# Router logits of the first two token blocks moved into the projection stage, with a PSUM accumulator shared by the projection and expert stages

A Trainium2 kernel in raw Bass, reviewed for correctness before it was run.

## The reference

~~~python
import numpy as np
import jax
import jax.numpy as jnp
def _softmax(x, axis=-1):
    return jax.nn.softmax(x, axis=axis)
def _gelu(x):
    return jax.nn.gelu(x, approximate=True)
def _silu(x):
    return jax.nn.silu(x)
def _sigmoid(x):
    return jax.nn.sigmoid(x)
def _layernorm(x, axis=-1, eps=1e-05):
    m = jnp.mean(x, axis=axis, keepdims=True)
    v = jnp.var(x, axis=axis, keepdims=True)
    return (x - m) / jnp.sqrt(v + eps)
def _scatter_add(tgt, idx, src, axis=0):
    return tgt.at[idx].add(src)
def _segment_sum(src, seg, n):
    return jax.ops.segment_sum(src, seg, n)
kernel_name = 'mk_sandwich_d1_jaxref_r4_a9de32'
def setup_inputs(seed: int=0):
    np.random.seed(seed)
    _w = jnp.asarray
    def _L0_attn_setup():
        import jax, jax.numpy as jnp
        import numpy as np
        B, S, D, H = (2, 512, 512, 16)
        HD = D // H
        SCALE = 1.0 / np.sqrt(D).astype(np.float32)
        key = jax.random.key(seed)
        k1, k2, k3 = jax.random.split(key, 3)
        x = jax.random.normal(k1, (B, S, D), dtype=jnp.float32)
        W_qkv = jax.random.normal(k2, (3 * D, D), dtype=jnp.float32) * (1.0 / np.sqrt(D))
        W_proj = jax.random.normal(k3, (D, D), dtype=jnp.float32) * (1.0 / np.sqrt(D))
        return {'x': x, 'W_qkv': W_qkv, 'W_proj': W_proj}
    _L0_attn_in = _L0_attn_setup()
    def _L0_ffn_setup():
        import jax, jax.numpy as jnp
        import numpy as np
        B, S, D = (2, 512, 512)
        MOE_D = 352
        E = 16
        K = 6
        ALPHA = 0.001
        def _moe_forward(x, gate_w, w_gate, w_up, w_down):
            b, s, d = x.shape
            T = b * s
            h = x.reshape(T, d)
            logits = h @ gate_w.T
            scores = jax.nn.softmax(logits.astype(jnp.float32), axis=-1)
            topk_w, topk_idx = jax.lax.top_k(scores, K)
            cw = jnp.zeros((T, E), jnp.float32)
            cw = cw.at[jnp.arange(T)[:, None], topk_idx].add(topk_w)
            y = jnp.zeros((T, d), x.dtype)
            for e in range(E):
                g = h @ w_gate[e].T
                u = h @ w_up[e].T
                out = jax.nn.silu(g) * u @ w_down[e].T
                y = y + cw[:, e:e + 1].astype(x.dtype) * out
            counts = jnp.sum(jax.nn.one_hot(topk_idx.reshape(b, s * K), E, dtype=jnp.float32), axis=1)
            ce = counts * (E / (s * K))
            scores_bse = scores.reshape(b, s, E)
            aux = jnp.mean(jnp.sum(ce * scores_bse.mean(axis=1), axis=1)) * ALPHA
            return (y.reshape(b, s, d), aux)
        key = jax.random.key(seed)
        ks = jax.random.split(key, 5)
        sd = 1.0 / np.sqrt(D)
        sm = 1.0 / np.sqrt(MOE_D)
        return {'x': jax.random.normal(ks[0], (B, S, D), jnp.float32), 'gate_w': jax.random.normal(ks[1], (E, D), jnp.float32) * sd, 'w_gate': jax.random.normal(ks[2], (E, MOE_D, D), jnp.float32) * sd, 'w_up': jax.random.normal(ks[3], (E, MOE_D, D), jnp.float32) * sd, 'w_down': jax.random.normal(ks[4], (E, D, MOE_D), jnp.float32) * sm}
    _L0_ffn_in = _L0_ffn_setup()
    _d = {'L0_attn_x': _L0_attn_in['x'], 'L0_attn_W_qkv': _L0_attn_in['W_qkv'], 'L0_attn_W_proj': _L0_attn_in['W_proj'], 'L0_ffn_gate_w': _L0_ffn_in['gate_w'], 'L0_ffn_w_gate': _L0_ffn_in['w_gate'], 'L0_ffn_w_up': _L0_ffn_in['w_up'], 'L0_ffn_w_down': _L0_ffn_in['w_down']}
    _x0 = _d['L0_attn_x']
    _d['L0_attn_x'] = jax.random.normal(jax.random.fold_in(jax.random.key(seed), 1), (1, 2048, 512), dtype=_x0.dtype)
    del _x0
    return _d
def reference(L0_attn_x, L0_attn_W_qkv, L0_attn_W_proj, L0_ffn_gate_w, L0_ffn_w_gate, L0_ffn_w_up, L0_ffn_w_down):
    def _L0_attn_ref(x, W_qkv, W_proj):
        import jax, jax.numpy as jnp
        import numpy as np
        B, S, D, H = (2, 512, 512, 16)
        HD = D // H
        SCALE = 1.0 / np.sqrt(D).astype(np.float32)
        b, s, d = x.shape
        qkv = x @ W_qkv.T
        q, k, v = jnp.split(qkv, 3, axis=-1)
        q = q.reshape(b, s, H, HD).transpose(0, 2, 1, 3)
        k = k.reshape(b, s, H, HD).transpose(0, 2, 1, 3)
        v = v.reshape(b, s, H, HD).transpose(0, 2, 1, 3)
        attn = jnp.einsum('bhqd,bhkd->bhqk', q, k) * SCALE
        causal = jnp.tril(jnp.ones((s, s), dtype=bool))
        attn = jnp.where(causal[None, None], attn, -jnp.inf)
        probs = jax.nn.softmax(attn, axis=-1)
        out = jnp.einsum('bhqk,bhkd->bhqd', probs, v)
        out = out.transpose(0, 2, 1, 3).reshape(b, s, d)
        return out @ W_proj.T
    def _L0_ffn_ref(x, gate_w, w_gate, w_up, w_down):
        import jax, jax.numpy as jnp
        import numpy as np
        B, S, D = (2, 512, 512)
        MOE_D = 352
        E = 16
        K = 6
        ALPHA = 0.001
        def _moe_forward(x, gate_w, w_gate, w_up, w_down):
            b, s, d = x.shape
            T = b * s
            h = x.reshape(T, d)
            logits = h @ gate_w.T
            scores = jax.nn.softmax(logits.astype(jnp.float32), axis=-1)
            topk_w, topk_idx = jax.lax.top_k(scores, K)
            cw = jnp.zeros((T, E), jnp.float32)
            cw = cw.at[jnp.arange(T)[:, None], topk_idx].add(topk_w)
            y = jnp.zeros((T, d), x.dtype)
            for e in range(E):
                g = h @ w_gate[e].T
                u = h @ w_up[e].T
                out = jax.nn.silu(g) * u @ w_down[e].T
                y = y + cw[:, e:e + 1].astype(x.dtype) * out
            counts = jnp.sum(jax.nn.one_hot(topk_idx.reshape(b, s * K), E, dtype=jnp.float32), axis=1)
            ce = counts * (E / (s * K))
            scores_bse = scores.reshape(b, s, E)
            aux = jnp.mean(jnp.sum(ce * scores_bse.mean(axis=1), axis=1)) * ALPHA
            return (y.reshape(b, s, d), aux)
        y, _aux = _moe_forward(x, gate_w, w_gate, w_up, w_down)
        return y
    x = L0_attn_x
    x = x + _layernorm(_L0_attn_ref(_layernorm(x, axis=-1), L0_attn_W_qkv, L0_attn_W_proj), axis=-1)
    x = x + _layernorm(_L0_ffn_ref(_layernorm(x, axis=-1), L0_ffn_gate_w, L0_ffn_w_gate, L0_ffn_w_up, L0_ffn_w_down), axis=-1)
    return x
_drawn_inputs = setup_inputs
def setup_inputs(seed=0):
    import zlib
    import numpy as np
    out = dict(_drawn_inputs(seed))
    spreads = {}
    factors = {}
    for name, (base, spread) in spreads.items():
        noise = np.random.default_rng([zlib.crc32(name.encode()), seed]).standard_normal(out[name].shape)
        drawn = base * np.exp(spread * noise) if base else spread * noise
        out[name] = jnp.asarray(drawn.astype(out[name].dtype))
    for name, factor in factors.items():
        out[name] = (out[name] * factor).astype(out[name].dtype)
    return out
~~~

## The kernel before

This version passed the check below.

Parts that the change does not touch are left out, as marked.

~~~python
from contextlib import ExitStack
import numpy as np
import concourse.bass as bass
from concourse import mybir
F32 = mybir.dt.float32
F32R = mybir.dt.float32r
ALU = mybir.AluOpType
ACT = mybir.ActivationFunctionType
AX_X = mybir.AxisListType.X
P = 128
T, D, H = 2048, 512, 16
HD = D // H
E, F, TOPK = 16, 352, 6
KC = D // P
NT = T // P
NB = 512
NTB = T // NB
EPS = 1e-5
SCALE = float(1.0 / np.sqrt(D))
MASKED = -1e30
LOWEST = -3e38
VW = 2 * HD + 1
PIECE = 256
VPIECES = D // PIECE
QK_PIECES = 2 * D // PIECE
PIECE_UNITS = PIECE // P * NTB
CHUNKS = E * F // P
PAIRS = CHUNKS // 2
SPLITS = 6
GROUP = 32
NGROUPS = E * F // GROUP
GPE = F // GROUP
# ... lines 33 to 45 left out
def one(ap, t):
    return ap[bass.ds(t, 1)].rearrange("a p d -> (a p) d")
def three_passes(nc, out, pairs, chunks, part=None):
    for c in part or range(chunks):
        a_hi, a_lo, b_hi, b_lo = pairs(c)
# ... lines 51 to 68 left out
def stage_embed_qkv(nc, x_dram, wqkv_dram, rows, v_all, ident, ln_consts, qk_dram, multi, head0_landed, parked, masks):
    with ExitStack() as ctx:
        sb = lambda n, s, d: ctx.enter_context(nc.sbuf_tensor(n, s, d))
        pb = lambda n, s: ctx.enter_context(nc.psum_tensor(n, s, F32))
        sem = lambda n: ctx.enter_context(nc.semaphore(n))
# ... lines 74 to 102 left out
        def slot_of(q):
            return (VPIECES + q) % 3
        def qk_units(eng, unit, before=lambda n: None):
            for q in range(QK_PIECES):
                for f in range(PIECE // P):
# ... lines 108 to 117 left out
        def _(sp):
            for s in range(4):
                sp.dma_start(x_in[:, s, :], x_dram[s]).then_inc(x_landed[s], 16)
                if s < VPIECES:
                    cols = slice(2 * D + s * PIECE, 2 * D + (s + 1) * PIECE)
                    sp.dma_start(w_raw[:, :, cols], wqkv_dram[:, :, cols]).then_inc(wv_landed[s], 16)
            def tile(t, k):
                if inside(t, 4, NT):
# ... lines 126 to 128 left out
                toks = bass.ds(t * P, P)
                sp.dma_start(f32(xT_hi[:, :, toks]), f32(xt_hi[:, k % 2])).then_inc(xT_copied[k % 2], 16)
                sp.dma_start(f32(xT_lo[:, :, toks]), f32(xt_lo[:, k % 2])).then_inc(xT_copied[k % 2], 16)
                if isinstance(t, int) and t == 3:
                    sp.dma_start(w_raw[:, :, 0:2 * D], wqkv_dram[:, :, 0:2 * D]).then_inc(wqk_landed, 16)
            stepped(sp, 4, 2, 4, NT, tile)
            def park(n, k, q, f, tb):
# ... lines 136 to 263 left out
        def _(pe):
# ... lines 265 to 286 left out
            def unit(n, k, q, f, tb):
                if isinstance(n, int) and n == 0:
                    for slot in range(2):
                        pe.wait_ge(xT_copied[slot], 32 * NT // 2)
                pe.wait_ge(wqk_lo_done, KC + q)
                if not isinstance(n, int) or n >= 2:
                    pe.wait_ge(unit_lo_done, n - 1)
                cols, toks = slice(f * P, (f + 1) * P), bass.ds(tb * NB, NB)
                three_passes(nc, qp[:, k, :],
                             lambda c: (w_hi[:, slot_of(q), c, cols], w_lo[:, slot_of(q), c, cols],
                                        xT_hi[:, c, toks], xT_lo[:, c, toks]), KC).then_inc(unit_ready, 1)
            qk_units(pe, unit)
S_TILES = [(j, kp, 2 * P * max(0, kp - 2 * j)) for j in range(NTB) for kp in range(2 * j + 2)]
NS = len(S_TILES)
J_FIRST = [next(t for t, s in enumerate(S_TILES) if s[0] == j) for j in range(NTB)]
J_LAST = [max(t for t, s in enumerate(S_TILES) if s[0] == j) for j in range(NTB)]
LAG = 4
RING = 5
PIECES = [(qb, kb) for qb in range(NT) for kb in range(qb // 4 + 1)]
NPC = len(PIECES)
QA = 12
NPC_A = sum(1 for qb, _ in PIECES if qb < QA)
PIECES_AT = (0, 0, 0, 0, 2, 2, 3, 3, 4, 1, 1, 3, 3, 3, 3, 2, 3, 2, 3, 2)
PIECES_AT_A = next(t for t in range(NS) if sum(PIECES_AT[:t]) >= NPC_A)
assert sum(PIECES_AT) == NPC and NS == len(PIECES_AT) and NS % RING == 0
SHARED_AT = {3: "max_b", 5: 3, 9: 0, 13: 1, 15: "max_a", 17: 2}
KQ_LOADS = 6
FW = VW + 1
HI_DVE, HI_DVE_LAST = {0, 2, 3, 9, 18}, {1, 2, 3, 5, 7, 8, 9, 11, 13, 15, 17, 19}
LO_POOL, LO_POOL_LAST = set(range(NS)) - {0, 7, 15, 18}, {0, 4, 8, 10, 11, 12, 14, 16, 18}
FIRST_AT = (0, 1, 2)
# ... lines 318 to 331 left out
def stage_attention(nc, rows, v_all, ident, qk_dram, multi, head0_landed, parked, masks, flat, wproj_dram, wgate_dram,
                    wproj_landed):
    with ExitStack() as ctx:
        sb = lambda n, s, d: ctx.enter_context(nc.sbuf_tensor(n, s, d))
        pb = lambda n, s: ctx.enter_context(nc.psum_tensor(n, s, F32))
        sem = lambda n: ctx.enter_context(nc.semaphore(n))
        K_ROWS, ROW_MAX = 3 * HD, 3 * HD
# ... lines 339 to 562 left out
        def _(pe):
# ... lines 564 to 575 left out
            def turn_maxima(h, part):
                tiles, done = (slice(0, QA), row_max_a) if part == "a" else (slice(QA, NT), row_max_b)
                pe.wait_ge(done, h + 1)
                nc.tensor.transpose(shared[0:tiles.stop - tiles.start, 0:P], row_max[:, tiles], ident[:]
# ... lines 580 to 586 left out
            def times_v(h, p, t, parts=(0, 1)):
# ... lines 588 to 590 left out
                for part in parts:
                    (wait_hi, wait_lo)[part](pe, h, t)
                    for b in range(2):
                        cols = slice(c0 + (P if b and kp >= 2 * j else 0), NB)
                        last = nc.tensor.matmul(op[0:VW, cols], vs[p][:, 2 * kp + b, :],
                                                (prob_hi, prob_lo)[part][:, t % RING, b, cols],
# ... lines 597 to 618 left out
            def head(h, p, visit, first, last):
                for t, (j, kp, c0) in enumerate(S_TILES):
# ... lines 621 to 635 left out
                    for part, ahead in ((0, pieces[:1]), (1, pieces[1:2])):
                        for n in ahead:
                            piece(h + 1, 1 - p, n)
                        if t >= LAG:
                            times_v(h, p, t - LAG, (part,))
                        elif not first:
                            times_v(h - 1, 1 - p, NS - LAG + t, (part,))
                    for n in pieces[2:]:
# ... lines 644 to 665 left out
                        turn_maxima(h + 1, "a")
                    if what == 2:
                        if last:
                            pe.wait_ge(out_read, h * NTB + 2)
                        else:
                            pe.wait_ge(max_a_out, h + 2)
                        turn_out(h * NTB + 2, 2)
            heads(pe, head)
            for t in range(NS - LAG, NS):
                times_v(H - 1, (H - 1) % 2, t)
            pe.wait_ge(out_read, H * NTB - 1)
            turn_out(H * NTB - 1, NTB - 1)
def stage_project(nc, x_dram, w_landed, w_proj, w_gate, wexp_dram, rows, ident, ln_consts, h_hi, h_lo, x1_dram,
                  x1, wg_hi, wg_lo, wexp_raw, wexp_hi, wexp_lo, x1_stored, h_copied):
    with ExitStack() as ctx:
        sb = lambda n, s, d: ctx.enter_context(nc.sbuf_tensor(n, s, d))
        pb = lambda n, s: ctx.enter_context(nc.psum_tensor(n, s, F32))
        sem = lambda n: ctx.enter_context(nc.semaphore(n))
        w_hi = sb("p_w_hi", [P, KC, D], F32R)
        w_lo = sb("p_w_lo", [P, KC, D], F32R)
        a_in = sb("a_in", [P, 2, D], F32)
        at_hi = sb("at_hi", [P, 2, KC, P], F32R)
        at_lo = sb("at_lo", [P, 2, KC, P], F32R)
        ht_hi = sb("ht_hi", [P, 2, KC, P], F32R)
        ht_lo = sb("ht_lo", [P, 2, KC, P], F32R)
        x_in = sb("p_x_in", [P, 4, D], F32)
        branch = sb("branch", [P, 2, D], F32)
        hn = sb("hn", [P, 2, D], F32)
        st = sb("p_st", [P, 2, 2, 6], F32)
        mv = sb("p_mv", [P, 2, 2, 2], F32)
        rstd = sb("p_rstd", [P, 2, 2, 1], F32)
        veps = sb("p_veps", [P, 2, 1], F32)
        tps = pb("p_tps", [P, 4, NB])
        prj = pb("p_prj", [P, 2, NB])
        w_hi_done, w_lo_done = sem("p_w_hi_done"), sem("p_w_lo_done")
        x_landed = [sem(f"p_x_landed{i}") for i in range(4)]
        a_copied, at_ready, at_hi_done, at_lo_done = (sem("p_a_copied"), sem("p_at_ready"), sem("p_at_hi_done"),
                                                      sem("p_at_lo_done"))
        veps_done = [sem(f"p_veps_done{i}") for i in range(2)]
        proj_ready, x1_ready = sem("p_proj_ready"), sem("p_x1_ready")
        stats1, aggr1, rstd1, branch_ready = sem("p_stats1"), sem("p_aggr1"), sem("p_rstd1"), sem("p_branch_ready")
        stats2, aggr2, rstd2, hn_ready = sem("p_stats2"), sem("p_aggr2"), sem("p_rstd2"), sem("p_hn_ready")
        ht_ready, ht_hi_done, ht_lo_done = sem("p_ht_ready"), sem("p_ht_hi_done"), sem("p_ht_lo_done")
        wexp_landed, wexp_hi_done, wexp_lo_done = sem("p_wexp_landed"), sem("p_wexp_hi_done"), sem("p_wexp_lo_done")
        block = ctx.enter_context(nc.Block())
        STEPS = NT + 2
        SPLIT_FROM = STEPS - SPLITS
        @block.sync
        def _(sp):
            for s in range(4):
                sp.dma_start(x_in[:, s, :], x_dram[s]).then_inc(x_landed[s], 16)
            def step(t, k):
                if isinstance(t, int) and t == 3:
                    sp.wait_ge(w_lo_done, KC + 1)
                    sp.dma_start(wexp_raw[:].rearrange("p c m n -> p (c m n)"), wexp_dram[:, 0, :]).then_inc(wexp_landed, 16)
                if inside(t, -2, NT):
                    sp.wait_ge(ht_lo_done, t - 1)
                    toks = bass.ds((t - 2) * P, P)
                    sp.dma_start(f32(h_hi[:, :, toks]), f32(ht_hi[:, k % 2])).then_inc(h_copied[k % 2], 16)
                    sp.dma_start(f32(h_lo[:, :, toks]), f32(ht_lo[:, k % 2])).then_inc(h_copied[k % 2], 16)
                if inside(t, 0, NT):
                    store(t, k)
            def store(t, k):
                sp.wait_ge(x1_ready, t + 1)
                sp.dma_start(one(x1_dram, t), x1[:, k % 4, :]).then_inc(x1_stored[k % 4], 16)
                if inside(t, 4, NT):
                    sp.dma_start(x_in[:, k % 4, :], one(x_dram, t + 4)).then_inc(x_landed[k % 4], 16)
            stepped(sp, 4, 2, 4, STEPS, step)
        @block.gpsimd
        def _(pool):
# ... lines 736 to 742 left out
            def step(t, k):
# ... lines 744 to 747 left out
                if inside(t, 0, NT):
                    pool.wait_ge(branch_ready, t + 1)
                    pool.wait_ge(x_landed[k % 4], (t - k % 4) * 4 + 16)
                    if inside(t, -4, NT):
                        pool.wait_ge(x1_stored[k % 4], (t - k % 4) * 4)
                    nc.gpsimd.tensor_tensor(x1[:, k % 4, :], branch[:, k % 2, :], x_in[:, k % 4, :],
                                            ALU.add).then_inc(x1_ready, 1)
                if isinstance(t, int) and t >= SPLIT_FROM:
                    i = t - SPLIT_FROM
                    pool.wait_ge(wexp_hi_done, i + 1)
                    nc.gpsimd.tensor_tensor(wexp_lo[:, i // 3, i % 3, :], wexp_raw[:, i // 3, i % 3, :],
                                            f32(wexp_hi[:, i // 3, i % 3, :]), ALU.subtract).then_inc(wexp_lo_done, 1)
            stepped(pool, 4, 2, 4, STEPS, step)
        @block.scalar
        def _(act):
# ... lines 763 to 778 left out
            for c in range(1, KC):
                nc.scalar.activation(w_hi[:, c], w_proj[:, c, :], ACT.Copy).then_inc(w_hi_done, 1)
            nc.scalar.activation(wg_hi[:], w_gate, ACT.Copy).then_inc(w_hi_done, 1)
            def step(t, k):
                if inside(t, 1, NT):
# ... lines 784 to 786 left out
                if inside(t, -2, NT):
                    act.wait_ge(ht_ready, t - 1)
                    if inside(t, -4, NT):
                        act.wait_ge(h_copied[k % 2], (t - k % 2) * 16 - 32)
                    nc.scalar.activation(ht_hi[:, k % 2].rearrange("p c q -> p (c q)"), tps[:, 2 + k % 2, :],
                                         ACT.Copy).then_inc(ht_hi_done, 1)
                if isinstance(t, int) and t >= SPLIT_FROM:
                    i = t - SPLIT_FROM
                    if i == 0:
                        act.wait_ge(wexp_landed, 16)
                    nc.scalar.activation(wexp_hi[:, i // 3, i % 3, :], wexp_raw[:, i // 3, i % 3, :],
                                         ACT.Copy).then_inc(wexp_hi_done, 1)
            stepped(act, 4, 2, 4, STEPS, step)
        @block.vector
        def _(dve):
# ... lines 802 to 814 left out
            def weight_low(c, lo, raw, hi):
                dve.wait_ge(w_hi_done, c + 1)
                nc.vector.tensor_tensor(lo, raw, f32(hi), ALU.subtract).then_inc(w_lo_done, 1)
            weight_low(0, w_lo[:, 0], w_proj[:, 0, :], w_hi[:, 0])
            attention_low(0, 0)
            for c in range(1, KC):
                weight_low(c, w_lo[:, c], w_proj[:, c, :], w_hi[:, c])
            weight_low(KC, wg_lo[:], w_gate, wg_hi[:])
            def step(t, k):
                if inside(t, 1, NT):
                    attention_low(t + 1, k + 1)
                if inside(t, 0, NT):
                    dve.wait_ge(proj_ready, t + 1)
                    statistics(t, 0, k % 2, prj[:, k % 2, :], stats1)
                    dve.wait_ge(stats1, t + 1)
                if inside(t, -1, NT):
                    dve.wait_ge(x1_ready, t)
                    statistics(t - 1, 1, (k - 1) % 2, x1[:, (k - 1) % 4, :], stats2)
                if inside(t, 0, NT):
                    aggregate(t, 0, k % 2, aggr1)
# ... lines 835 to 843 left out
                if inside(t, 0, NT):
                    if inside(t, -2, NT):
                        dve.wait_ge(x1_ready, t - 1)
                    normalise(t, 0, k % 2, prj[:, k % 2, :], branch[:, k % 2, :], rstd1, branch_ready)
                if inside(t, -1, NT):
                    if not (isinstance(t, int) and t < 3):
                        dve.wait_ge(ht_ready, t - 2)
                    normalise(t - 1, 1, (k - 1) % 2, x1[:, (k - 1) % 4, :], hn[:, (k - 1) % 2, :], rstd2, hn_ready)
            stepped(dve, 4, 2, 4, STEPS, step)
        @block.tensor
        def _(pe):
# ... lines 855 to 862 left out
            def step(t, k):
                if inside(t, 1, NT):
                    turn_attention(t + 1, k + 1)
                if inside(t, 0, NT):
# ... lines 867 to 871 left out
                    for c in range(KC):
                        if first:
                            pe.wait_ge(w_lo_done, c + 1)
                        last = three_passes(nc, prj[:, j, :], lambda c: (at_hi[:, j, c], at_lo[:, j, c],
                                                                         w_hi[:, c], w_lo[:, c]), KC, (c,))
                    last.then_inc(proj_ready, 1)
                if inside(t, -2, NT):
                    pe.wait_ge(hn_ready, t - 1)
                    if not (isinstance(t, int) and t < 4):
                        pe.wait_ge(ht_lo_done, t - 3)
                    for c in range(KC):
                        last = nc.tensor.transpose(tps[:, 2 + k % 2, c * P:(c + 1) * P],
                                                   hn[:, k % 2, c * P:(c + 1) * P], ident[:])
                    last.then_inc(ht_ready, 1)
            stepped(pe, 4, 2, 4, STEPS, step)
def router_views(buffer):
    flat, views, at = buffer[:].rearrange("p a d -> p (a d)"), [], 0
    for width in (E, E + 2, E + 2, 8, 1, 1):
        views.append(flat[:, at:at + NT * width].rearrange("p (t e) -> p t e", t=NT))
        at += NT * width
    assert at <= 2 * D
    return views
def stage_experts(nc, w_dram, cw_dram, x1_dram, out_dram, rows, ident, ln_consts, h_hi, h_lo, x1, spare,
                  wg_hi, wg_lo, x1_stored, h_copied, w_raw,
                  w_hi0, w_lo0):
    with ExitStack() as ctx:
        sb = lambda n, s, d: ctx.enter_context(nc.sbuf_tensor(n, s, d))
        pb = lambda n, s: ctx.enter_context(nc.psum_tensor(n, s, F32))
        sem = lambda n: ctx.enter_context(nc.semaphore(n))
        GATE, UP, DOWN = 0, 1, 2
        ROUTE_STEPS = 7 + 2 * NTB
        SPLIT_AT = {2: [0], 3: [1], 4: [2], 5: [3], 6: [4, 5]}
        w_hi = [w_hi0, sb("m_w_hi1", [P, 2, 3, NB], F32R)]
        w_lo = [w_lo0, sb("m_w_lo1", [P, 2, 3, NB], F32R)]
        cwb = sb("cwb", [P, 2, 2, NB], F32)
        gate = sb("m_gate", [P, 2, NB], F32)
        gated = sb("m_gated", [P, 2, NB], F32)
        act_f = sb("m_act", [P, 2, NB], F32)
        act_hi = sb("m_act_hi", [P, 2, 2, NB], F32R)
        act_lo = sb("m_act_lo", [P, 2, 2, NB], F32R)
        logits, scores, rest, best, top, total = router_views(spare)
        cw = logits
        by_expert = x1[0:E].rearrange("p a d -> p (a d)")
        st = sb("m_st", [P, NTB, 6], F32)
        mv = sb("m_mv", [P, NTB, 2], F32)
        rstd = sb("m_rstd", [P, NTB, 1], F32)
        veps = sb("m_veps", [P, NTB, 1], F32)
        gp = pb("m_gp", [P, 2, NB])
        up = pb("m_up", [P, 2, NB])
        yp = pb("m_yp", [P, NTB, NB])
        w_landed, w_hi_done, w_split = sem("m_w_landed"), sem("m_w_hi_done"), sem("m_w_split")
        cw_landed = [sem(f"m_cw_landed{i}") for i in range(2)]
        g_ready, u_ready, gate_done, gated_done = sem("m_g_ready"), sem("m_u_ready"), sem("m_gate_done"), sem("m_gated_done")
        act_done, act_hi_done, act_lo_done = sem("m_act_done"), sem("m_act_hi_done"), sem("m_act_lo_done")
        rows_cleared, y_ready, y_added = sem("m_rows_cleared"), sem("m_y_ready"), sem("m_y_added")
        stats, aggr, rstd_done, ln_ready, out_ready = (sem("m_stats"), sem("m_aggr"), sem("m_rstd_done"),
                                                        sem("m_ln_ready"), sem("m_out_ready"))
        veps_done = sem("m_veps_done")
        last_x1_landed, last_out_ready, last_out_stored = (sem("m_last_x1_landed"), sem("m_last_out_ready"),
                                                           sem("m_last_out_stored"))
        x1_landed = [sem(f"m_x1_landed{i}") for i in range(4)]
        out_stored = [sem(f"m_out_stored{i}") for i in range(4)]
        marks_set, route, exp_done = sem("m_marks_set"), sem("m_route"), sem("m_exp_done")
        cw_ready, cwT_turned, cwT_ready = sem("m_cw_ready"), sem("m_cwT_turned"), sem("m_cwT_ready")
        cw_first, cw_stored = sem("m_cw_first"), sem("m_cw_stored")
        logits_ready, logits_copied, logits_turned = sem("m_logits_ready"), sem("m_logits_copied"), sem("m_logits_turned")
        block = ctx.enter_context(nc.Block())
        UNITS = PAIRS * NTB
        LAST_PAIR = UNITS - NTB
        def units(eng, step):
            stepped(eng, NTB, (UNITS - 2 * NTB) // (2 * NTB), 2 * NTB, UNITS, step)
        def from_unit(u, least):
            return not isinstance(u, int) or u >= least
        @block.sync
        def _(sp):
            w_quarters = w_dram.rearrange("p a (q n) -> p (a q) n", q=NTB)
            def load_raw(u):
                sp.dma_start(w_raw[:].rearrange("p c m n -> p (c m n)"),
                             w_quarters[:, bass.ds(u + NTB, NTB), :].rearrange("p a n -> p (a n)")).then_inc(w_landed, 16)
            load_raw(0)
# ... lines 952 to 956 left out
            def step(u, k):
                if from_unit(u, 2):
                    sp.wait_ge(act_done, u * 2 - 2)
                tb = k % NTB
# ... lines 961 to 963 left out
                for c in range(2):
                    g0 = (u - tb) * (2 * P // GROUP // NTB) + c * (P // GROUP)
                    sp.dma_start(cwb[:, k % 2, c, :],
                                 cw_dram[bass.ds(g0, P // GROUP), tb * NB:(tb + 1) * NB].unsqueeze(1)
                                 .to_broadcast([P // GROUP, GROUP, NB])).then_inc(cw_landed[k % 2], 16)
                if tb == 0 and from_unit(u, 1) and not (isinstance(u, int) and u >= LAST_PAIR):
                    sp.wait_ge(w_split, u * 3)
                    load_raw(u)
                if isinstance(u, int) and u == NTB - 1:
                    store_routing(1, E, 0, T, cw_stored, 1)
                if isinstance(u, int) and u == LAST_PAIR:
                    for s in range(4):
                        sp.wait_ge(x1_stored[s], 16 * NT // 4)
                    for s in range(4):
                        sp.dma_start(x1[:, s, :], x1_dram[s]).then_inc(x1_landed[s], 16)
                    for s in range(2):
                        sp.dma_start(spare[:, s, :], x1_dram[NT - 2 + s]).then_inc(last_x1_landed, 16)
            units(sp, step)
            for t in range(NT - 2):
                sp.wait_ge(out_ready, t + 1)
                sp.dma_start(out_dram[t], x1[:, t % 4, :]).then_inc(out_stored[t % 4], 16)
                if 2 <= t < NT - 4:
                    sp.wait_ge(out_stored[(t - 2) % 4], 16 * ((t - 2) // 4 + 1))
                    sp.dma_start(x1[:, (t + 2) % 4, :], x1_dram[t + 2]).then_inc(x1_landed[(t + 2) % 4], 16)
            for s in range(2):
                sp.wait_ge(last_out_ready, s + 1)
# ... lines 990 to 994 left out
        def _(pool):
# ... lines 996 to 998 left out
            def split_piece(u0, k, i):
                c, m = i // 3, i % 3
                dst = (k // NTB + 1) % 2
                if i == 0:
                    pool.wait_ge(w_landed, u0 * 4 + 16)
                    if from_unit(u0, 1):
                        pool.wait_ge(y_ready, u0 * 4)
                nc.gpsimd.tensor_copy(w_hi[dst][:, c, m, :], w_raw[:, c, m, :]).then_inc(w_hi_done, 2)
                pool.wait_ge(w_hi_done, u0 * 3 + 2 * (i + 1))
                nc.gpsimd.tensor_tensor(w_lo[dst][:, c, m, :], w_raw[:, c, m, :], f32(w_hi[dst][:, c, m, :]),
                                        ALU.subtract).then_inc(w_split, 2)
            def step(u, k):
                for c in range(2):
# ... lines 1012 to 1014 left out
                    pool.wait_ge(gated_done, n + 1)
                    if from_unit(u, 1):
                        pool.wait_ge(act_lo_done, n - 1)
                    nc.gpsimd.tensor_tensor(act_f[:, c, :], gated[:, c, :], cwb[:, k % 2, c, :],
# ... lines 1019 to 1033 left out
            def residual(tb):
                for t in range(NTB * tb, min(NTB * (tb + 1), NT - 2)):
                    pool.wait_ge(ln_ready, t + 1)
                    pool.wait_ge(x1_landed[t % 4], 16 * (t // 4 + 1))
                    nc.gpsimd.tensor_tensor(x1[:, t % 4, :], x1[:, t % 4, :], rows[:, t, :],
                                            ALU.add).then_inc(out_ready, 1)
            units(pool, step)
# ... lines 1041 to 1043 left out
        def _(act):
            def copy_logits(b):
                act.wait_ge(logits_ready, b + 1)
                nc.scalar.activation(by_expert[:, b * NB:(b + 1) * NB], yp[0:E, b, :], ACT.Copy).then_inc(logits_copied, 1)
            def exponentials(b):
                act.wait_ge(route, b * ROUTE_STEPS + 2)
                tiles = slice(b * NTB, (b + 1) * NTB)
                nc.scalar.activation(logits[:, tiles], logits[:, tiles], ACT.Exp).then_inc(exp_done, 1)
            def copy_routing(b):
                act.wait_ge(cwT_turned, b + 1)
                nc.scalar.activation(by_expert[:, b * NB:(b + 1) * NB], yp[0:E, b, :], ACT.Copy).then_inc(cwT_ready, 1)
            for slot in range(4):
                act.wait_ge(x1_stored[slot], 16 * NT // 4)
            copy_logits(0)
            for b in range(1, NTB):
# ... lines 1059 to 1071 left out
            def step(u, k):
# ... lines 1073 to 1078 left out
                for c in range(2):
                    if from_unit(u, 1):
                        silu(u, c)
                    high_part(u, k, c)
            units(act, step)
        @block.vector
        def _(dve):
            def router(b):
                tiles, at = slice(b * NTB, (b + 1) * NTB), b * ROUTE_STEPS
                raw = yp[:, b, 0:NTB * E].rearrange("p (t e) -> p t e", t=NTB)
                dve.wait_ge(logits_turned, b + 1)
                nc.vector.tensor_reduce(top[:, tiles, 0], raw, AX_X, ALU.max).then_inc(route, 1)
                dve.wait_ge(route, at + 1)
# ... lines 1092 to 1116 left out
            def add_up(u, tb):
                if isinstance(u, int) and u == NTB - 2:
                    dve.wait_ge(rows_cleared, 1)
                for s in range(NTB):
                    dve.wait_ge(y_ready, u * 4 + (s + 1))
                    t = NTB * tb + s
                    if isinstance(u, int) and u < NTB - 1:
                        nc.vector.tensor_copy(rows[:, t, :], yp[:, s, :]).then_inc(y_added, 1)
                    else:
                        nc.vector.tensor_tensor(rows[:, t, :], yp[:, s, :], rows[:, t, :], ALU.add).then_inc(y_added, 1)
            def statistics(tb):
                tiles = range(NTB * tb, NTB * (tb + 1))
# ... lines 1129 to 1140 left out
            def times_gate(u, c):
                dve.wait_ge(gate_done, u * 2 + (c + 1))
                dve.wait_ge(u_ready, u * 2 + (c + 1))
                if from_unit(u, 1):
                    dve.wait_ge(act_done, u * 2 + (c - 1))
                nc.vector.tensor_tensor(gated[:, c, :], up[:, c, :], gate[:, c, :], ALU.mult).then_inc(gated_done, 1)
            def step(u, k):
# ... lines 1148 to 1150 left out
                for c in range(2):
                    if from_unit(u, 1):
                        times_gate(u, c)
                    if isinstance(u, int) and u > LAST_PAIR and c:
                        statistics(u - LAST_PAIR - 1)
                    dve.wait_ge(act_hi_done, u * 2 + (c + 1))
                    nc.vector.tensor_tensor(act_lo[:, k % 2, c, :], act_f[:, c, :], f32(act_hi[:, k % 2, c, :]),
                                            ALU.subtract).then_inc(act_lo_done, 1)
                    if c == 0 and from_unit(u, 1):
                        add_up(u - 1, (k - 1) % NTB)
                    if isinstance(u, int) and u > LAST_PAIR and c:
# ... lines 1162 to 1172 left out
        def _(pe):
            def hidden(u, k, c, between=None):
                w, tb = (k // NTB) % 2, k % NTB
                n = u * 2 + c
                if c == 0 and tb == 0 and from_unit(u, 1):
                    pe.wait_ge(w_split, u * 3)
                if from_unit(u, 1):
                    pe.wait_ge(gated_done, n - 1)
                toks = slice(tb * NB, (tb + 1) * NB)
                for m, bank, ready in ((GATE, gp, g_ready), (UP, up, u_ready)):
                    if m == UP and between:
                        between()
                    three_passes(nc, bank[:, c, :],
                                 lambda kc: (w_hi[w][:, c, m, kc * P:(kc + 1) * P], w_lo[w][:, c, m, kc * P:(kc + 1) * P],
                                             h_hi[:, kc, toks], h_lo[:, kc, toks]), KC).then_inc(ready, 1)
            def down(u, k, halves=(0, 1)):
                w = (k // NTB) % 2
                pe.wait_ge(act_lo_done, u * 2 + (halves[-1] + 1))
                for s in range(NTB):
                    if halves[0]:
                        pass
                    elif from_unit(u, 1):
                        pe.wait_ge(y_added, u * 4 + (s - 3))
                    elif s == 0:
                        pe.wait_ge(cwT_ready, NTB)
                    tile = slice(s * P, (s + 1) * P)
                    last = three_passes(nc, yp[:, s, :],
                                        lambda c: (act_hi[:, k % 2, c, tile], act_lo[:, k % 2, c, tile],
                                                   w_hi[w][:, c, DOWN, :], w_lo[w][:, c, DOWN, :]), 2, halves)
                    if halves[-1] == 1:
                        last.then_inc(y_ready, 1)
            def router_logits(b):
                toks = slice(b * NB, (b + 1) * NB)
                for slot in range(2):
                    pe.wait_ge(h_copied[slot], (b + 1) * 32 * NTB // 2)
                three_passes(nc, yp[0:E, b, :], lambda kc: (wg_hi[:, kc, :], wg_lo[:, kc, :], h_hi[:, kc, toks],
                                                            h_lo[:, kc, toks]), KC).then_inc(logits_ready, 1)
            def turn_logits(b):
                pe.wait_ge(logits_copied, b + 1)
                for q in range(NTB):
                    last = nc.tensor.transpose(yp[:, b, q * E:(q + 1) * E],
                                               by_expert[:, b * NB + q * P:b * NB + (q + 1) * P], ident[0:E, 0:E])
                last.then_inc(logits_turned, 1)
            def turn_routing(b):
                pe.wait_ge(cw_ready, b + 1)
                for q in range(NTB):
                    last = nc.tensor.transpose(yp[0:E, b, q * P:(q + 1) * P], cw[:, b * NTB + q, :], ident[:])
                last.then_inc(cwT_turned, 1)
            router_logits(0)
            for b in range(1, NTB):
                router_logits(b)
                turn_logits(b - 1)
            def step(u, k):
                if isinstance(u, int) and u == 0:
                    hidden(u, k, 0, lambda: turn_logits(NTB - 1))
                    for b in range(NTB - 1):
                        turn_routing(b)
                    hidden(u, k, 1)
                    turn_routing(NTB - 1)
                    return
                hidden(u, k, 0)
                down(u - 1, k - 1)
                hidden(u, k, 1)
# ... lines 1236 to 1238 left out
def build_layer(nc, x, wqkv, wproj, wgate, wexp, out):
    qk_dram = nc.dram_tensor("qk_parts", [4, D, T], F32, kind="Internal").ap()
    x1_dram = nc.dram_tensor("x1_tiles", [NT, P, D], F32, kind="Internal").ap()
    cw_dram = nc.dram_tensor("routing", [NGROUPS, T], F32, kind="Internal").ap()
    x_tiles = x.rearrange("(n p) d -> n p d", p=P)
    out_tiles = out.rearrange("(n p) d -> n p d", p=P)
    with ExitStack() as ctx:
        rows = ctx.enter_context(nc.sbuf_tensor("rows", [P, NT, D], F32))
        ident = ctx.enter_context(nc.sbuf_tensor("ident", [P, P], F32))
        ln_consts = ctx.enter_context(nc.sbuf_tensor("ln_consts", [P, 2], F32))
        with nc.sbuf_tensor("multi", [P, 2, T], F32R) as multi:
            pass
        flat = ctx.enter_context(nc.sbuf_tensor("multi_raw", [P, 2 * T], F32))
        head0_landed = ctx.enter_context(nc.semaphore("head0_landed"))
        wproj_landed = ctx.enter_context(nc.semaphore("wproj_landed"))
        with ExitStack() as early:
            v_all = early.enter_context(nc.sbuf_tensor("v_all", [P, H, NT, VW], F32R))
            masks = {n: early.enter_context(nc.sbuf_tensor(n, shape, dtype)) for n, shape, dtype in (
# ... lines 1257 to 1260 left out
            parked = [early.enter_context(nc.semaphore(f"qk_parked{i}")) for i in range(2)]
# ... lines 1262 to 1265 left out
        h_hi = ctx.enter_context(nc.sbuf_tensor("h_hi", [P, KC, T], F32R))
        h_lo = ctx.enter_context(nc.sbuf_tensor("h_lo", [P, KC, T], F32R))
        wexp_hi = ctx.enter_context(nc.sbuf_tensor("wexp_hi", [P, 2, 3, NB], F32R))
        wexp_lo = ctx.enter_context(nc.sbuf_tensor("wexp_lo", [P, 2, 3, NB], F32R))
        x1 = ctx.enter_context(nc.sbuf_tensor("x1", [P, 4, D], F32))
        wg_hi = ctx.enter_context(nc.sbuf_tensor("wg_hi", [P, KC, E], F32R))
        wg_lo = ctx.enter_context(nc.sbuf_tensor("wg_lo", [P, KC, E], F32R))
        x1_stored = [ctx.enter_context(nc.semaphore(f"x1_stored{i}")) for i in range(4)]
        h_copied = [ctx.enter_context(nc.semaphore(f"h_copied{i}")) for i in range(2)]
        w_proj = flat[:, 0:KC * D].rearrange("p (k n) -> p k n", k=KC)
        w_gate = flat[:, KC * D:KC * (D + E)].rearrange("p (k n) -> p k n", k=KC)
        wexp_raw = flat[:, 0:SPLITS * NB].rearrange("p (c m n) -> p c m n", c=2, m=3)
        spare = flat[:, SPLITS * NB:2 * T].rearrange("p (a d) -> p a d", a=2)
        stage_project(nc, x_tiles, wproj_landed, w_proj, w_gate, wexp, rows, ident, ln_consts, h_hi, h_lo,
                      x1_dram, x1, wg_hi, wg_lo, wexp_raw, wexp_hi, wexp_lo, x1_stored, h_copied)
        stage_experts(nc, wexp, cw_dram, x1_dram, out_tiles, rows, ident, ln_consts, h_hi, h_lo, x1, spare,
                      wg_hi, wg_lo, x1_stored, h_copied, wexp_raw, wexp_hi, wexp_lo)
def kernel(L0_attn_x, L0_attn_W_qkv, L0_attn_W_proj, L0_ffn_gate_w, L0_ffn_w_gate, L0_ffn_w_up, L0_ffn_w_down):
    import concourse.bacc as bacc
    from concourse.bass_utils import run_bass_kernel_spmd
    def contraction_first(w):
        return np.ascontiguousarray(np.asarray(w).T.reshape(KC, P, -1).transpose(1, 0, 2))
    def hidden_chunks(w):
        w = np.asarray(w).reshape(CHUNKS, P, KC, P)
        return w.transpose(3, 0, 2, 1).reshape(P, CHUNKS, NB)
    down = np.asarray(L0_ffn_w_down).transpose(0, 2, 1).reshape(CHUNKS, P, D).transpose(1, 0, 2)
    experts = np.stack([hidden_chunks(L0_ffn_w_gate), hidden_chunks(L0_ffn_w_up), down], axis=2)
    arrays = {
        "x": np.ascontiguousarray(np.asarray(L0_attn_x).reshape(T, D)),
# ... lines 1295 to 1300 left out
    aps = {n: nc.dram_tensor(n, a.shape, mybir.dt.from_np(a.dtype), kind="ExternalInput").ap() for n, a in arrays.items()}
    out = nc.dram_tensor("out", (T, D), F32, kind="ExternalOutput").ap()
# ... lines 1303 to 1306 left out
~~~

## The change

The router logits for token blocks 0 and 1 depend only on normalised tiles that are finished well before the projection stage ends. The change issues them on TensorE in the last two pipeline steps of that stage, which have no projection left to do, so the expert stage opens with two blocks of logits already in PSUM. To make this possible, `yp` and `logits_ready` move up to `build_layer`, and the projection accumulator `prj` becomes a view of `yp` banks 2 and 3. The waits in `down` are also rewritten in a flatter form.

~~~diff
--- before.py
+++ after.py
@@ -674,10 +674,18 @@
             for t in range(NS - LAG, NS):
                 times_v(H - 1, (H - 1) % 2, t)
             pe.wait_ge(out_read, H * NTB - 1)
             turn_out(H * NTB - 1, NTB - 1)
+ROUTED_EARLY = 2
+def router_logits(nc, pe, b, yp, wg_hi, wg_lo, h_hi, h_lo, h_copied, ready):
+    toks = slice(b * NB, (b + 1) * NB)
+    for slot in range(2):
+        pe.wait_ge(h_copied[slot], (b + 1) * 32 * NTB // 2)
+    three_passes(nc, yp[0:E, b, :], lambda kc: (wg_hi[:, kc, :], wg_lo[:, kc, :], h_hi[:, kc, toks],
+                                                h_lo[:, kc, toks]), KC).then_inc(ready, 1)
 def stage_project(nc, x_dram, w_landed, w_proj, w_gate, wexp_dram, rows, ident, ln_consts, h_hi, h_lo, x1_dram,
-                  x1, wg_hi, wg_lo, wexp_raw, wexp_hi, wexp_lo, x1_stored, h_copied):
+                  x1, wg_hi, wg_lo, wexp_raw, wexp_hi, wexp_lo, x1_stored, h_copied,
+                  yp, logits_ready):
     with ExitStack() as ctx:
         sb = lambda n, s, d: ctx.enter_context(nc.sbuf_tensor(n, s, d))
         pb = lambda n, s: ctx.enter_context(nc.psum_tensor(n, s, F32))
         sem = lambda n: ctx.enter_context(nc.semaphore(n))
@@ -695,9 +703,9 @@
         mv = sb("p_mv", [P, 2, 2, 2], F32)
         rstd = sb("p_rstd", [P, 2, 2, 1], F32)
         veps = sb("p_veps", [P, 2, 1], F32)
         tps = pb("p_tps", [P, 4, NB])
-        prj = pb("p_prj", [P, 2, NB])
+        prj = yp[:, 2:4, :]
         w_hi_done, w_lo_done = sem("p_w_hi_done"), sem("p_w_lo_done")
         x_landed = [sem(f"p_x_landed{i}") for i in range(4)]
         a_copied, at_ready, at_hi_done, at_lo_done = (sem("p_a_copied"), sem("p_at_ready"), sem("p_at_hi_done"),
                                                       sem("p_at_lo_done"))
@@ -882,8 +890,11 @@
                     for c in range(KC):
                         last = nc.tensor.transpose(tps[:, 2 + k % 2, c * P:(c + 1) * P],
                                                    hn[:, k % 2, c * P:(c + 1) * P], ident[:])
                     last.then_inc(ht_ready, 1)
+                if isinstance(t, int) and t >= NT:
+                    pe.wait_ge(w_lo_done, KC + 1)
+                    router_logits(nc, pe, t - NT, yp, wg_hi, wg_lo, h_hi, h_lo, h_copied, logits_ready)
             stepped(pe, 4, 2, 4, STEPS, step)
 def router_views(buffer):
     flat, views, at = buffer[:].rearrange("p a d -> p (a d)"), [], 0
     for width in (E, E + 2, E + 2, 8, 1, 1):
@@ -891,10 +902,9 @@
         at += NT * width
     assert at <= 2 * D
     return views
 def stage_experts(nc, w_dram, cw_dram, x1_dram, out_dram, rows, ident, ln_consts, h_hi, h_lo, x1, spare,
-                  wg_hi, wg_lo, x1_stored, h_copied, w_raw,
-                  w_hi0, w_lo0):
+                  wg_hi, wg_lo, x1_stored, h_copied, yp, logits_ready, w_raw, w_hi0, w_lo0):
     with ExitStack() as ctx:
         sb = lambda n, s, d: ctx.enter_context(nc.sbuf_tensor(n, s, d))
         pb = lambda n, s: ctx.enter_context(nc.psum_tensor(n, s, F32))
         sem = lambda n: ctx.enter_context(nc.semaphore(n))
@@ -917,9 +927,8 @@
         rstd = sb("m_rstd", [P, NTB, 1], F32)
         veps = sb("m_veps", [P, NTB, 1], F32)
         gp = pb("m_gp", [P, 2, NB])
         up = pb("m_up", [P, 2, NB])
-        yp = pb("m_yp", [P, NTB, NB])
         w_landed, w_hi_done, w_split = sem("m_w_landed"), sem("m_w_hi_done"), sem("m_w_split")
         cw_landed = [sem(f"m_cw_landed{i}") for i in range(2)]
         g_ready, u_ready, gate_done, gated_done = sem("m_g_ready"), sem("m_u_ready"), sem("m_gate_done"), sem("m_gated_done")
         act_done, act_hi_done, act_lo_done = sem("m_act_done"), sem("m_act_hi_done"), sem("m_act_lo_done")
@@ -933,9 +942,9 @@
         out_stored = [sem(f"m_out_stored{i}") for i in range(4)]
         marks_set, route, exp_done = sem("m_marks_set"), sem("m_route"), sem("m_exp_done")
         cw_ready, cwT_turned, cwT_ready = sem("m_cw_ready"), sem("m_cwT_turned"), sem("m_cwT_ready")
         cw_first, cw_stored = sem("m_cw_first"), sem("m_cw_stored")
-        logits_ready, logits_copied, logits_turned = sem("m_logits_ready"), sem("m_logits_copied"), sem("m_logits_turned")
+        logits_copied, logits_turned = sem("m_logits_copied"), sem("m_logits_turned")
         block = ctx.enter_context(nc.Block())
         UNITS = PAIRS * NTB
         LAST_PAIR = UNITS - NTB
         def units(eng, step):
@@ -1188,26 +1197,18 @@
             def down(u, k, halves=(0, 1)):
                 w = (k // NTB) % 2
                 pe.wait_ge(act_lo_done, u * 2 + (halves[-1] + 1))
                 for s in range(NTB):
-                    if halves[0]:
-                        pass
-                    elif from_unit(u, 1):
+                    if halves[0] == 0 and from_unit(u, 1):
                         pe.wait_ge(y_added, u * 4 + (s - 3))
-                    elif s == 0:
+                    if s == 0 and not from_unit(u, 1):
                         pe.wait_ge(cwT_ready, NTB)
                     tile = slice(s * P, (s + 1) * P)
                     last = three_passes(nc, yp[:, s, :],
                                         lambda c: (act_hi[:, k % 2, c, tile], act_lo[:, k % 2, c, tile],
                                                    w_hi[w][:, c, DOWN, :], w_lo[w][:, c, DOWN, :]), 2, halves)
                     if halves[-1] == 1:
                         last.then_inc(y_ready, 1)
-            def router_logits(b):
-                toks = slice(b * NB, (b + 1) * NB)
-                for slot in range(2):
-                    pe.wait_ge(h_copied[slot], (b + 1) * 32 * NTB // 2)
-                three_passes(nc, yp[0:E, b, :], lambda kc: (wg_hi[:, kc, :], wg_lo[:, kc, :], h_hi[:, kc, toks],
-                                                            h_lo[:, kc, toks]), KC).then_inc(logits_ready, 1)
             def turn_logits(b):
                 pe.wait_ge(logits_copied, b + 1)
                 for q in range(NTB):
                     last = nc.tensor.transpose(yp[:, b, q * E:(q + 1) * E],
@@ -1217,11 +1218,11 @@
                 pe.wait_ge(cw_ready, b + 1)
                 for q in range(NTB):
                     last = nc.tensor.transpose(yp[0:E, b, q * P:(q + 1) * P], cw[:, b * NTB + q, :], ident[:])
                 last.then_inc(cwT_turned, 1)
-            router_logits(0)
             for b in range(1, NTB):
-                router_logits(b)
+                if b >= ROUTED_EARLY:
+                    router_logits(nc, pe, b, yp, wg_hi, wg_lo, h_hi, h_lo, h_copied, logits_ready)
                 turn_logits(b - 1)
             def step(u, k):
                 if isinstance(u, int) and u == 0:
                     hidden(u, k, 0, lambda: turn_logits(NTB - 1))
@@ -1275,12 +1276,15 @@
         w_proj = flat[:, 0:KC * D].rearrange("p (k n) -> p k n", k=KC)
         w_gate = flat[:, KC * D:KC * (D + E)].rearrange("p (k n) -> p k n", k=KC)
         wexp_raw = flat[:, 0:SPLITS * NB].rearrange("p (c m n) -> p c m n", c=2, m=3)
         spare = flat[:, SPLITS * NB:2 * T].rearrange("p (a d) -> p a d", a=2)
+        logits_ready = ctx.enter_context(nc.semaphore("logits_ready"))
+        yp = ctx.enter_context(nc.psum_tensor("yp", [P, NTB, NB], F32))
         stage_project(nc, x_tiles, wproj_landed, w_proj, w_gate, wexp, rows, ident, ln_consts, h_hi, h_lo,
-                      x1_dram, x1, wg_hi, wg_lo, wexp_raw, wexp_hi, wexp_lo, x1_stored, h_copied)
+                      x1_dram, x1, wg_hi, wg_lo, wexp_raw, wexp_hi, wexp_lo, x1_stored, h_copied, yp,
+                      logits_ready)
         stage_experts(nc, wexp, cw_dram, x1_dram, out_tiles, rows, ident, ln_consts, h_hi, h_lo, x1, spare,
-                      wg_hi, wg_lo, x1_stored, h_copied, wexp_raw, wexp_hi, wexp_lo)
+                      wg_hi, wg_lo, x1_stored, h_copied, yp, logits_ready, wexp_raw, wexp_hi, wexp_lo)
 def kernel(L0_attn_x, L0_attn_W_qkv, L0_attn_W_proj, L0_ffn_gate_w, L0_ffn_w_gate, L0_ffn_w_up, L0_ffn_w_down):
     import concourse.bacc as bacc
     from concourse.bass_utils import run_bass_kernel_spmd
     def contraction_first(w):
~~~

## The check

The check is the build for the chip, then a run in the instruction-level simulator with its race detector on. The run must end, and the outputs must be finite and agree with the reference within bounds. The ways it can end:

A. it passes
B. a data race: two accesses to the same memory (SBUF, PSUM or DRAM) that nothing orders, a PSUM bank conflict among them
C. a semaphore race: a wait that different increments can meet, or an increment or clear that is not ordered with a wait and can change what the wait sees
D. deadlock or hang: instructions wait on each other for ever, whether the build finds the cycle, the simulator stops, or the run times out
E. NaN or inf turns up in an output or on the way
F. wrong values: finite, but they differ from the reference by more than the check allows
G. a read of memory that was never written or still holds another tile's data, or an access out of bounds
H. the build refuses the kernel: no space, an operand or instruction that the hardware rules do not allow, or a check of the builder such as low-precision accumulation
I. the chip stops the program with an error

## The review, before the run

**PSUM space and aliasing.** `yp` is `[P, NTB, NB]` fp32, which is four banks. In the projection stage `tps` takes the other four, so the total is exactly 8. In the expert stage `gp` and `up` take 2 + 2 beside `yp`, again 8. `yp` is allocated after the `early` stack closes, so the attention tensors are already freed.

`prj = yp[:, 2:4, :]` covers banks 2 and 3, while the early logits go to `yp[0:E, b, :]` with b = 0 and 1. No bank is shared inside the projection stage, so DVE reads of `prj` cannot meet the new matmuls. Indexing a view again is already done with `w_proj`, `spare` and `wexp_raw`.

**When the early logits run.** The guard is `isinstance(t, int) and t >= NT`. `stepped(pe, 4, 2, 4, STEPS, step)` unrolls steps 0–3, loops over 4–11, and unrolls 12–17. The existing `SPLIT_FROM = 12` guard relies on the same layout. Steps 16 and 17 are therefore ints and give b = 0 and 1, which matches `ROUTED_EARLY = 2`. The expert loop supplies b = 2 and 3. Each block is computed once.

**h_hi / h_lo against the copying DMAs.** The wait is `(b + 1) * 32 * NTB // 2`, which is 64 and then 128 per slot. Each tile adds 32 to its slot, and tiles 0 and 2 (or 1 and 3) make 64.

A later DMA could only fill the count early if two tiles of one slot were in flight. ACT rules that out by waiting `h_copied[k % 2]` for `(t - k % 2) * 16 - 32` before rewriting `ht_hi`. Tile 4 needs 64 first and tile 8 needs 128, so each threshold names one fixed set of DMAs. The copies that may still be running write tokens of later tiles, which are disjoint from the tokens read.

**wg_hi / wg_lo.** `weight_low(KC, wg_lo[:], ...)` is the fifth increment of `w_lo_done` and itself waits for `w_hi_done` ≥ 5. The new `pe.wait_ge(w_lo_done, KC + 1)` asks for 5, so both halves are ordered before the matmul.

**logits_ready.** The count reaches 2 in the projection block and 4 after blocks 2 and 3. `copy_logits(b)` waits for `b + 1`. Only PE increments it, in block order, so each threshold identifies its bank. It is allocated beside `x1_stored` and `h_copied`, which already live across both stages.

**Expert stage start.** PE now begins with `turn_logits(0)`, which waits for `logits_copied` ≥ 1. ACT produces that after `x1_stored` and `logits_ready`, and neither depends on new PE work. PE then runs `router_logits(2)`, `turn_logits(1)`, `router_logits(3)` and `turn_logits(2)`.

Block 2 overwrites a former `prj` bank. DVE's last read of it lies in the previous `nc.Block`, the same stage boundary that covered `yp` over `prj` before. Each `turn_logits(b)` rewrites its bank only after ACT has copied it. `hidden` still starts after the waits of 256 on both slots.

**Deadlock in the projection tail.** At step 16 PE waits only for early tiles, between the transposes of tiles 14 and 15. By then `ht_lo_done` ≥ 13 implies `h_copied` is well past 64. Nothing upstream waits for the logits.

**down.** `halves[0] == 0 and from_unit(u, 1)` equals the old second branch. The `cwT_ready` wait still fires at s = 0 for unit 0, before any `yp` bank is overwritten. For later units only the `y_added` waits remain, as before.

**Accumulation bits and numerics.** Each early group has a bank to itself and uses the same `three_passes` sequence, operands and 16 output partitions as before. The skill page on PSUM says a group's opening matmul clears bits over its whole bank for the quadrants it writes. Here that touches no open neighbour, because the `prj` groups sit in other banks.

**Signatures.** Both calls pass `yp, logits_ready` in the declared positions.

**Least trusted place.** The bank handover across the stage boundary deserves the least trust: `prj` to blocks 2 and 3, and `tps` to `gp` and `up`. It rests on the block boundary, but the passing version relied on it in the same way.

Chances: A 0.91, B 0.03, C 0.015, D 0.015, E 0.005, F 0.01, G 0.005, H 0.01, I 0.00.

Forecast: A.

## The result

The version passed the check.

## Which parts matter

Each of these was run through the same check:

- the change without its part at lines 937 to 937 (from `logits_ready, logits_copied, logits_turned = sem("m_logits_ready"), se`) of the kernel before: deadlocked ("DeadlockException: Deadlock detected! / simulate(): machine quiescent with 29 timeline(s) still parked — deadlock: /   core 0 I-10808: parked on DeviceAcquire { device: Engine { engine: Activation, component: WAIT_STAGE }, role: OTHER, parts: DeviceParts { mask: 65535, mode: 0 } }")

## Why

The run shows that this version passes. One run with a part left out isolates the semaphore handover. The rest below is read from the code.

**`logits_ready` must be one semaphore in both stages.** The passing version drops `logits_ready` from the `sem("m_logits_ready")` line and uses the parameter. The projection stage adds 2 (blocks 0 and 1) and the expert stage adds 2 more (blocks 2 and 3). `act.wait_ge(logits_ready, b + 1)` then asks for 1, 2, 3 and 4.

The run without that edit deadlocked. There the old line rebinds the name to a fresh semaphore, so the two early increments go to an object that ACT never reads.
- In PE's order, `turn_logits(0)` at b = 1 stands before `router_logits` at b = 2. The latter is the first increment of the fresh semaphore.
- In ACT's order, the wait in `copy_logits(0)` stands before its own increment of `logits_copied`.

PE therefore waits for `logits_copied` ≥ 1 from ACT, while ACT waits for `logits_ready` ≥ 1 from PE. The message shows an instruction parked on the Activation engine's wait stage, which fits. It does not name the semaphore.

**Operands of the early logits.** Steps 16 and 17 are unrolled, so `t - NT` is 0 and 1.
- The waits on each `h_copied` slot are 64 and 128. At step 16 PE has already waited for `ht_lo_done` ≥ 13, so tiles 11 and 12 were rewritten in `ht_hi`.
- ACT's `(t - k % 2) * 16 - 32` then gives at least 160 for slot 1 and 192 for slot 0. Both waits are already met and cannot hang.
- `wg_lo` is the fifth increment of `w_lo_done`, and `pe.wait_ge(w_lo_done, KC + 1)` asks for 5. The projection matmuls only ask for up to 4. Without the new wait the order on `wg_lo` would be indirect: SP waits for `w_lo_done` ≥ 5 at t = 3 before it starts the copies of tiles 1 and 3, which `h_copied[1]` ≥ 64 needs (not run).

**Banks inside the projection stage.** `prj = yp[:, 2:4, :]` keeps the projection groups in banks 2 and 3 of `yp`, and the logits use 0 and 1. Had `prj` covered banks 0 and 1, logits and projections would have shared banks. The Trainium skill's PSUM page says an opening matmul clears the written bits over its whole bank in the quadrants it writes. No projection group is still open at steps 16 and 17, so in that variant the thing to trace would be DVE's reads of `prj`, not the bits. That variant was not run.

**Reuse of `prj` banks for blocks 2 and 3.** PE's step 17 waits `hn_ready` ≥ 16. On DVE, the normalisation of tile 15 that signals this follows `dve.wait_ge(x1_ready, t)` at t = 16. `x1_ready` 16 needs `branch_ready` 16, which follows DVE's last read of `prj`. So the visible waits order that read before the expert stage's `router_logits`, besides whatever the block boundary does.

**`tps` under `gp` and `up`.** Block 3 waits for 256 on each `h_copied` slot before the first `hidden`. SP starts those DMAs only after `ht_lo_done`, so the reads of the `ht` tiles in `tps[:, 2:4, :]` are over. The code that uses the other half of `tps`, for the attention tiles, is left out.

**`down`.** From unit 1 on, `y_added` is still awaited for halves that start at 0. The `down` of unit 0 still waits for `cwT_ready` ≥ 4 before it writes `yp`.

**Not settled.** Most of the body of `three_passes` and all of `stepped` are left out, as is the exact bank placement. Whether the block boundary alone would order the handover was not run, and neither was the change without its new `w_lo_done` wait.

## On a chip

The pass covers one simulated run and no chip run is shown. The Trainium skill's PSUM page says that two engines on one bank and quadrant at once raise an error and can spoil data on the chip. The `yp` handovers keep clear of that only as far as the waits in the code order them, and whether the change saves time was not measured.

## The review in hindsight

The forecast was right. The deciding step was the count "The count reaches 2 in the projection block and 4 after blocks 2 and 3", set against ACT's waits of 1 to 4. The run with the old semaphore line kept confirms that the change depends on both stages using one semaphore. The review took the sharing as given and did not spell out that a local `sem("m_logits_ready")` would have rebound the parameter.

One real weakness concerns the place it trusted least. It says the handover "rests on the block boundary, but the passing version relied on it in the same way". That argues from the earlier pass, although waits in the code close it for `prj` and for the half of `tps` that holds the `ht` tiles. `hn_ready` ≥ 16 at PE's step 17 depends on `x1_ready` 16, and so on `branch_ready` 16, which follows the last read of `prj`. For that half of `tps`, the `h_copied` waits of 256 imply `ht_lo_done`. The review mentions those waits of 256 but does not use them for this.

Its remark on `down` is sound. The visible call for unit 0 runs `down` with both halves, where the rewritten conditions give the same waits as before.

## What to carry to other kernels

When work moves from one stage to an earlier one, check that the semaphore it signals is the same object in both stages. A local allocation left under the old name hides the early increments, and the run with that line kept deadlocked. Then write out the order of waits and increments on each engine from the start of the later stage, because the first increment there may now stand behind a wait that needs it. When accumulators come to share a PSUM tensor, assign each open group its own bank and trace the last read of a bank to its next write through the waits.
